# A change to a kernel

A Trainium2 kernel in raw Bass. Each change is traced through the code before it is run; then its result is given, and at the end why.

## The inputs

From the reference program:

~~~python
kernel_name = 'mk_sandwich_d2_jaxref_r8_cc9c5e'
~~~

The reference program's inputs, by name, type and shape:

~~~text
L0_attn_x: float32 [4, 1024, 128]
L0_attn_qkv_w: float32 [128, 384]
L0_attn_qkv_b: float32 [384]
L0_attn_out_w: float32 [128, 128]
L0_attn_out_b: float32 [128]
L0_attn_g_attn: float32 [128]
L0_attn_b_attn: float32 [128]
L0_attn_g1: float32 [128]
L0_attn_b1: float32 [128]
L0_attn_g2: float32 [128]
L0_attn_b2: float32 [128]
L0_attn_w_ctx: float32 [128, 128]
L0_attn_w_x: float32 [128, 128]
L0_attn_b_inl: float32 [128]
L0_attn_ff_w1: float32 [128, 512]
L0_attn_ff_b1: float32 [512]
L0_attn_ff_w2: float32 [512, 128]
L0_attn_ff_b2: float32 [128]
L0_ffn_Wg: float32 [128, 8]
L0_ffn_bg: float32 [8]
L0_ffn_W1: float32 [8, 128, 512]
L0_ffn_b1: float32 [8, 512]
L0_ffn_W2: float32 [8, 512, 128]
L0_ffn_b2: float32 [8, 128]
L1_attn_norm_w: float32 [128]
L1_attn_norm_b: float32 [128]
L1_attn_in_proj_w: float32 [128, 512]
L1_attn_conv_w: float32 [256, 4]
L1_attn_conv_b: float32 [256]
L1_attn_x_proj_w: float32 [256, 96]
L1_attn_dt_proj_w: float32 [64, 256]
L1_attn_dt_proj_b: float32 [256]
L1_attn_A_log: float32 [256, 16]
L1_attn_D_param: float32 [256]
L1_attn_out_proj_w: float32 [256, 128]
L1_ffn_g_info: float32 [12, 2, 128]
L1_ffn_W_qkv: float32 [128, 384]
L1_ffn_W_proj: float32 [128, 128]
L1_ffn_b_proj: float32 [128]
~~~

## The kernel

This version passes the check below. Parts that the changes do not touch are left out, as marked.

~~~python
from contextlib import ExitStack
import concourse.bass as bass
from concourse import mybir
F32 = mybir.dt.float32
BF16 = mybir.dt.bfloat16
I32 = mybir.dt.int32
ALU = mybir.AluOpType
ACT = mybir.ActivationFunctionType
AX = mybir.AxisListType
P = 128
B, S, D = 4, 1024, 128
CH = 512
H, HD = 16, 8
SCALE = float(HD) ** -0.5
GH = 4
GROUPS = B * H // GH
# ... lines 17 to 19 left out
R_MASK = NS * HD
HR = R_MASK + 2
# ... lines 22 to 24 left out
QT = S // P
REG = 5
XQ = 32
FF = 512
E = 8
DI, DS, DR, KC = 256, 16, 64, 4
# ... lines 31 to 41 left out
def build(nc, a, out):
    scratch_q = nc.dram_tensor("scratch_q", [B * H, HR, S], BF16).ap()
    scratch_k = nc.dram_tensor("scratch_k", [B * H, HR, S], BF16).ap()
    ROWS = B * S + (E - 1) * P
    scratch_xs, scratch_ys = (nc.dram_tensor(name, [ROWS, D], F32).ap() for name in ("scratch_xs", "scratch_ys"))
# ... lines 47 to 50 left out
    with ExitStack() as ctx:
        def sb(name, shape, dt=F32):
            return ctx.enter_context(nc.sbuf_tensor(name, shape, dt))
        phase_sems = []
        def sem(name):
            phase_sems.append(nc.alloc_semaphore(name))
            return phase_sems[-1]
# ... lines 58 to 65 left out
        early = ("cols", "qkv_w", "v_bias", "ident", "mean_w", "centre_w", "head_sel", "head_back")
        halves = (("ident_h", "ident_b"), ("mask_qk_h", "mask_qk"), ("mask_kq_h", "mask_kq"))
        for name, shape, dt in (
# ... lines 69 to 74 left out
                ("ident", [P, P], F32), ("mean_w", [P, P], F32), ("centre_w", [P, P], F32),
                ("head_sel", [P, H], F32), ("head_back", [H, P], F32), ("sim_sum", [H, P], F32), ("iota", [P, CH // P, E], F32),
                ("ident_h", [P, 2, P], BF16), ("mask_qk_h", [P, 2, P], BF16), ("mask_kq_h", [P, 2, P], BF16),
                ("exp_sel", [E, E, P], BF16), ("bc_sel", [6 * DS, 2 * DS, P], BF16)):
            w[name] = sb("w_" + name, shape, dt)
        def col(name, i=0):
            at = COLS[name][0] + i
            return w["cols"][:, at:at + 1]
        eps_col = sb("eps_col", [P, 2])
        a_neg = sb("a_neg", [P, CI * DS])
# ... lines 85 to 94 stand in the diff
        ps = ctx.enter_context(nc.psum_tensor("ps", [P, 8, CH], F32))
        def chunks(slot):
            return [work[:, slot, c * CH:(c + 1) * CH] for c in range(2)]
        def bank(c, i):
            return ps[:, 4 * c + i, :]
        XR, DEV, SQ, RSTD, NRM = (chunks(i) for i in range(5))
        TT_ = chunks(10)
        HID = [work[:, 15 + 2 * c:17 + 2 * c, :].rearrange("p a n -> p (a n)").rearrange("p (m n) -> p m n", m=4)
# ... lines 103 to 106 left out
        def parts_at(slot):
            return [work[:, slot:slot + 3, :].rearrange("p a n -> p (a n)")[:, 1536 * c:1536 * (c + 1)].bitcast(BF16)
# ... lines 109 to 111 left out
        CONV = work[:, 17:20, :].rearrange("p a n -> p (a n)")[:, 0:CI * (KC - 1 + S)].rearrange("p (i n) -> p i n", i=CI)
        def norm_sems(tag):
            return {k: sem(f"{tag}_{k}") for k in ("centred", "squared", "var", "log", "rstd", "out", "affine")}
        pair = (SQ, RSTD, [bank(c, 0) for c in range(2)], [bank(c, 3) for c in range(2)])
        def norm_pe(pe, s, n, src, ready, tiles=pair):
            sq, _, centred, var = tiles
            for c in range(len(sq)):
                ready(pe, c)
                nc.tensor.matmul(centred[c], w["centre_w"][:, :], src[c], start=True, stop=True).then_inc(s["centred"], 1)
# ... lines 121 to 139 left out
        def norm_dve(dve, s, n, dst, gain=None, shift=None, tiles=pair):
            _, rstd, centred, _ = tiles
            for c in range(len(rstd)):
                dve.wait_ge(s["rstd"], n + c)
                nc.vector.tensor_tensor(dst[c], centred[c], rstd[c], ALU.mult).then_inc(s["out"], 1)
# ... lines 145 to 148 left out
        def qkv_sems(tag):
            d = {k: sem(f"{tag}_{k}") for k in ("qk", "v", "qk_sb", "part1", "rest", "part2", "part3", "v_kept")}
# ... lines 151 to 173 left out
        def qkv_dve(dve, s, n, b, biased, parts):
            for c in range(2):
                dve.wait_ge(s["v"], n + c)
                dst = v_tok[:, bass.ds(b * S, S)].rearrange("p (g k f) -> p g k f", g=H // GH, k=QT)[:, :, 4 * c:4 * c + 4, :]
                src = bank(c, 3).rearrange("p (k g f) -> p g k f", k=4, g=H // GH)
                if biased:
                    shift = w["v_bias"][:, :].rearrange("p (k g f) -> p g k f", k=4, g=H // GH)
                    ins = nc.vector.tensor_tensor(dst, src, shift, ALU.add)
                else:
                    ins = nc.vector.tensor_scalar(dst, src, 1.0, None, ALU.mult)
# ... lines 184 to 190 left out
        def qkv_store(sp, s, n, b, stored, parts):
            for t in range(3):
                for c in range(2):
                    sp.wait_ge(s[f"part{t + 1}"], n + c)
                    for i, (dram, slots) in enumerate(((scratch_q, SLOTS_Q), (scratch_k, SLOTS_K))):
                        for k, part in enumerate(slots):
                            if part == t:
                                sp.dma_start(dram[bass.ds(b * H, H), k * HD:(k + 1) * HD, c * CH:(c + 1) * CH],
# ... lines 199 to 205 stand in the diff
        KP = [work[:, 7 + i, :].bitcast(BF16).rearrange("p (r n) -> p r n", r=2) for i in range(NB)]
        VP = [work[:, 10 + i, :].rearrange("p (k j d) -> p k j d", k=QT, j=GH) for i in range(NB)]
        EB = [[work[:, 13 + 2 * i + pr, :].rearrange("p (a n) -> p a n", a=2) for pr in range(2)] for i in range(2)]
        EX = work[:, 18, :].rearrange("p (a n) -> p a n", a=2)
        OS = chunks(17)
        SX = work[:, 20, 0:XQ]
        ZEROS = work[:, 19, :]
        SA = [ps[:, i, :] for i in range(3)]
# ... lines 214 to 234 stand in the diff
            for qh in range(2):
                for kc in range(QT):
                    off = max(0, P * kc - CH * qh) if causal else 0
                    if off < CH:
                        s2.append((qh, kc, off, causal and P * kc >= CH * qh))
                if NX and qh == 0:
                    s2.append(("x", None, 0, False))
            NQ = len(s2)
            lastk = [max(u[1] for u in s2 if u[0] == qh) for qh in range(2)]
            ends = [max(n for n, u in enumerate(s2) if u[0] == o) for o in ([0, "x", 1] if NX else [0, 1])]
            NO = len(ends)
            ex_at, slot_at, regular = [], [], []
            for u in s2:
                ex_at.append(sum(1 if x[0] == "x" else 2 for x in s2[:len(ex_at)]))
                slot_at.append(len(regular) % 2)
# ... lines 250 to 256 stand in the diff
                    m -= 1
                return ex_at[m] + pr + 1 - (NEX if m < 0 else 0)
            def after_values(n):
                if s2[n][0] == "x":
# ... lines 261 to 282 stand in the diff
            def sp_load(sp, gi, p):
# ... lines 284 to 298 stand in the diff
                    sp.dma_start(scratch_x.rearrange("b g p n -> (b g) p n")[gi, :, :], SX).then_inc(o_stored[o], 16)
                else:
                    q = 1 if o else 0
# ... lines 302 to 334 stand in the diff
                            pe.wait_ge(sems["x_half"], gi + 1)
# ... lines 336 to 360 stand in the diff
                        for par in range(2):
                            rows = slice(RT * par, RT * par + HR + 3)
                            for i in range(2):
                                at = XQ * (2 * kc + i)
                                mm = nc.tensor.matmul(SB[0][:, par, at:at + XQ], KP[p][rows, i, kc * P:(kc + 1) * P],
                                                      x_cols(p, 2 * i + par)[rows, :], start=True, stop=True)
                    mm.then_inc(sems["scores2"], 1)
                    return
                for pr in range(2):
                    wait_count(pe, sems["exp_done"], gi, NEX, after_scores(n, pr))
                    for par in range(2):
                        rows = slice(RT * par, RT * par + HR + 3)
                        mm = nc.tensor.matmul(SB[pr][:, par, off:CH], KP[p][rows, pr, kc * P:(kc + 1) * P],
                                              q_cols(p, 2 * pr + par, qh * CH + off, CH - off)[rows, :], start=True, stop=not diag)
                    if diag:
                        for part in range(2):
                            for par in range(2):
                                rows = slice(RT * par, RT * par + RT)
                                cols = P if part else 64
                                mm = nc.tensor.matmul(SB[pr][:, par, off:off + cols], w["ident_h"][rows, part, :],
                                                      w["mask_kq_h"][rows, part, 0:cols], start=False, stop=part == 1)
                    mm.then_inc(sems["scores2"], 1)
            def pe_values(pe, gi, p, n):
                if n == 0:
                    pe.wait_ge(sems["v_ready"], gi + 1)
                qh, kc, off, _ = s2[n]
# ... lines 387 to 389 left out
                if qh == "x":
                    pe.wait_ge(sems["exp_done"], gi * NEX + ex_at[n] + 1)
                    for kc in range(QT):
                        for par in range(2):
                            for i in range(2):
                                at, h = XQ * (2 * kc + i), 2 * i + par
                                mm = nc.tensor.matmul(OB[32 * h:32 * h + 32, 0:XQ], VP[p][:, kc, h, :], EX[:, par, at:at + XQ],
                                                      start=(kc == 0), stop=(kc == QT - 1))
                    mm.then_inc(sems["pv_done"], 1)
                    return
                pe.wait_ge(sems["exp_done"], gi * NEX + ex_at[n] + 2)
                for j in range(GH):
                    src = EB[slot_at[n]][j // 2][:, j % 2, off:CH]
                    mm = nc.tensor.matmul(OB[32 * j:32 * j + 32, off:CH], VP[p][:, kc, j, :], src,
                                          start=(kc == 0), stop=(kc == lastk[qh]))
                mm.then_inc(sems["pv_done"], 1)
            def pe_step(pe, gi, p, k, ahead):
                def maxima(items):
# ... lines 408 to 413 stand in the diff
                    if n + 2 < NQ:
                        pe_scores(pe, gi, p, k, n + 2)
                    elif ahead:
                        pe_scores(pe, gi + 1, (p + 1) % NB, k + (p + 1) // NB, n + 2 - NQ)
                    maxima(plan[2 * n + 1])
            def act_step(act, gi, p, previous):
                for n in range(NQ):
                    qh, _, off, _ = s2[n]
                    wait_count(act, sems["pv_done"], gi, NQ, after_values(n))
                    if qh == "x":
                        act.wait_ge(sems["scores2"], gi * NEX + ex_at[n] + 1)
                        nc.scalar.activation(EX, SB[0], ACT.Exp, scale=SCALE).then_inc(sems["exp_done"], 1)
                    else:
                        for pr in range(2):
                            act.wait_ge(sems["scores2"], gi * NEX + ex_at[n] + pr + 1)
                            nc.scalar.activation(EB[slot_at[n]][pr][:, :, off:CH], SB[pr][:, :, off:CH], ACT.Exp,
                                                 scale=SCALE).then_inc(sems["exp_done"], 1)
                    for o in range(NO - 1):
                        if n == ends[o] + 1:
                            act_copy(act, gi, o)
                    if n == 0 and previous:
                        act_copy(act, gi - 1, NO - 1)
            def act_copy(act, gi, o):
                act.wait_ge(sems["pv_done"], gi * NQ + ends[o] + 1)
# ... lines 438 to 480 stand in the diff
            sems, NO, NX, NQ, NP1, LEAD = (t[n] for n in ("sems", "NO", "NX", "NQ", "NP1", "LEAD"))
            ahead = [min(2, GROUPS - 1 - g) for g in range(GROUPS)]
            v_init, s_w2 = sem(f"{tag}_v_init"), sem(f"{tag}_w")
            s_init = [sem(f"{tag}_init{p}") for p in range(NB)]
            s_xrows = t["s_xrows"]
            with nc.Block() as block:
                @block.sync
                def _(sp):
                    for q in range(NO):
                        sp.sem_inc(t["o_stored"][q], 16)
                    for g in range(NB):
                        sp.wait_ge(s_init[g], 1)
                        t["sp_load"](sp, g, g)
                        if NX:
# ... lines 495 to 501 stand in the diff
                    for g in range(GROUPS):
                        t["sp_step"](sp, g, g % NB, g + 1 < GROUPS, g + NB < GROUPS)
                    if loads:
                        sp.wait_ge(s_w2, 16 * len(loads))
                        sp.wait_ge(v_init, 2 * NB + 1)
                        for at in range(0, ROWS, 8 * P):
                            n = min(8, (ROWS - at) // P)
                            dst = scratch_xs[at:at + n * P, :].rearrange("(p r) d -> p (r d)", p=P)
                            sp.dma_start(dst, ZEROS[:, 0:n * D]).then_inc(s_w2, 16)
                        sp.wait_ge(s_w2, 16 * (len(loads) + (ROWS + 8 * P - 1) // (8 * P)))
                    for q in range(NO):
# ... lines 513 to 522 stand in the diff
                        t["pe_step"](pe, g, g % NB, g // NB + 1, ahead[g])
                @block.scalar
                def _(act):
                    act.preload_act_table_set("natural_log_exp_and_others")
                    for g in range(GROUPS):
                        t["act_step"](act, g, g % NB, g > 0)
                    t["act_copy"](act, GROUPS - 1, NO - 1)
# ... lines 530 to 542 stand in the diff
                    nc.gpsimd.tensor_copy(VP[p][:, :, :, 0:HD], rows).then_inc(sems["v_ready"], 1)
                @block.gpsimd
                def _(pool):
                    for p in range(1, NB):
                        pool.memset(KP[p], 1.0).then_inc(s_init[p], 1)
                    for p in range(NB):
                        pool.memset(VP[p], 0.0).then_inc(v_init, 1)
                        pool.wait_ge(v_init, 2 * p + 1)
                        pool.memset(VP[p][:, :, :, HD:2 * HD], 1.0).then_inc(v_init, 1)
                        pool.wait_ge(v_init, 2 * p + 2)
# ... lines 553 to 561 stand in the diff
        with nc.Block() as block:
            @block.sync
            def _(sp):
                for name in early:
                    dst = w[name][tuple(slice(None) for _ in w[name].shape)]
                    sp.dma_start(dst, a[name]).then_inc(s_w, 16)
                for name, of in halves:
                    for r in (0, RT):
                        src = a[of].rearrange("(h i) n -> i h n", h=2)
                        sp.dma_start(w[name][r:r + RT, :, :], src).then_inc(s_halves, 16)
                sp.wait_ge(s_halves, 16 * 2 * len(halves))
                sp.wait_ge(s_zero, 1)
                for b in range(B):
                    hs = slice(b * H, (b + 1) * H)
                    for dram in (scratch_q, scratch_k):
                        sp.dma_start(dram[hs, R_MASK:HR, :], zero_tile[0:2 * H, :]).then_inc(s_rows0, 16)
                sp.wait_ge(s_rows0, 16 * 2 * B)
            @block.gpsimd
            def _(pool):
# ... lines 581 to 587 stand in the diff
                act.preload_act_table_set("natural_log_exp_and_others")
                act.wait_ge(s_w, 16 * len(early))
                act.wait_ge(s_gate[7], 1)
                nc.scalar.activation(a_neg[:, :], a_neg[:, :],
                                     ACT.Exp).then_inc(s_gate[0], 1)
                nc.scalar.activation(gate_tmp[:, 0:1], col("q_gate"), ACT.Square).then_inc(s_gate[1], 1)
                act.wait_ge(s_gate[2], 1)
                nc.scalar.activation(gate_tmp[0:H, 1:2], ps[0:H, 0, 0:1], ACT.Ln).then_inc(s_gate[3], 1)
# ... lines 596 to 607 left out
            def _(dve):
# ... lines 609 to 614 left out
                nc.vector.tensor_tensor(gate_tmp[:, 3:4], col("q_gate"), ps[:, 1, 0:1], ALU.mult).then_inc(s_gate[6], 1)
# ... lines 616 to 619 left out
        a_norm.update({k: sem(f"a_norm_{k}") for k in ("log2", "rstd2", "out2")})
        RSTD2 = chunks(14)
        a_x = [sem(f"a_x{c}") for c in range(2)]
        a_free, a_turned, a_copied, a_kept, a_centred_read = (
            sem("a_" + k) for k in ("free", "turned", "copied", "kept", "centred_read"))
        a_stored = [[sem(f"a_stored{s}{c}") for c in range(2)] for s in range(2)]
        A_PARTS = [PARTS, parts_at(15)]
        x_dram = a["x"]
        with nc.Block() as block:
            @block.sync
            def _(sp):
                for s in range(2):
                    for c in range(2):
                        sp.sem_inc(a_stored[s][c], 16)
# ... lines 634 to 651 left out
            def _(pe):
                pe.sem_inc(a_free, 2)
                with pe.Fori(0, B) as b:
                    pe.wait_ge(a_centred_read, b + 1)
                    for c in range(2):
                        pe.wait_ge(a_x[c], b * 16 + 16)
                        for t in range(4):
                            mm = nc.tensor.transpose(ps[:, 4 * c, t * P:(t + 1) * P], XIN[c][:, t, :], w["ident"][:, :])
                        mm.then_inc(a_turned, 1)
                        pe.wait_ge(a_turned, b * 2 + c + 1)
                        pe.sem_inc(a_free, 1)
# ... lines 663 to 678 left out
            def _(dve):
                dve.sem_inc(a_centred_read, 1)
                with dve.Fori(0, B // 2) as i:
                    for s in range(2):
# ... lines 683 to 687 left out
                        for c in range(2):
                            dve.wait_ge(a_norm["rstd2"], n + c)
                            nc.vector.tensor_tensor(XN[c], bank(c, 0), RSTD2[c], ALU.mult).then_inc(a_norm["out2"], 1)
# ... lines 691 to 694 left out
                            nc.vector.tensor_tensor(h0[:, bass.ds(b * S + c * CH, CH)], bank(c, 0), RSTD[c],
                                                    ALU.mult).then_inc(a_norm["out"], 1)
                        dve.wait_ge(a_norm["out"], n + 1)
                        dve.sem_inc(a_centred_read, 1)
# ... lines 699 to 701 left out
            def _(pool):
                with pool.Fori(0, B) as b:
                    for c in range(2):
                        pool.wait_ge(a_copied, b * 2 + c + 1)
                        nc.gpsimd.tensor_copy(x_res[:, bass.ds(b * S + c * CH, CH)], XR[c]).then_inc(a_kept, 1)
# ... lines 707 to 720 left out
        g_ol = [sem(f"g_ol{c}") for c in range(C)]
        cs = {k: sem("g_" + k) for k in ("den_log", "den_inv", "ol", "att", "ctx", "xa", "rec", "tanh", "vel", "xs", "xa2", "ffh", "gelu",
                                         "ffy", "xa3", "xr1", "scaled", "factor")}
        cs["drag"] = [sem(f"g_drag{c}") for c in range(C)]
# ... lines 725 to 728 left out
        with nc.Block() as block:
            @block.sync
            def _(sp):
                def load(t):
                    for c in range(C):
                        src = heads_o[t * 2 + c // 2, :, :, (c % 2) * CH:(c % 2 + 1) * CH]
                        sp.dma_start(G_OL[c], src).then_inc(g_ol[c], 16)
                        src = dens_o[t * 2 + c // 2, :, :, (c % 2) * CH:(c % 2 + 1) * CH]
                        sp.dma_start(G_DEN[c], src).then_inc(g_ol[c], 16)
# ... lines 738 to 811 left out
            def _(dve):
                dve.sem_inc(cs["xr1"], C)
                with dve.Fori(0, TR) as t:
# ... lines 815 to 817 left out
                    for c in range(C):
                        dve.wait_ge(cs["den_inv"], n + c)
                        nc.vector.tensor_tensor(G_OL[c], G_OL[c], G_DEN[c], ALU.mult).then_inc(cs["ol"], 1)
# ... lines 821 to 826 left out
                    for s in range(STEPS):
                        k = t * (C * STEPS) + C * s + 1
                        for c in range(C):
# ... lines 830 to 839 left out
                            if s + 1 < STEPS and c % 2 == 0:
                                dve.wait_ge(cs["xs"], k + c)
                                nc.vector.scalar_tensor_tensor(out=G_CW[c], in0=G_GV[c], scalar=0.9, in1=G_XS[c],
                                                               op0=ALU.mult, op1=ALU.subtract).then_inc(cs["drag"][c], 1)
# ... lines 844 to 857 left out
            def _(pool):
                pool.memset(FACTOR, 0.9).then_inc(cs["factor"], 1)
                pool.wait_ge(cs["factor"], 1)
                with pool.Fori(0, TR) as t:
                    for s in range(STEPS - 1):
                        for c in range(1, C, 2):
                            pool.wait_ge(cs["xs"], t * (C * STEPS) + C * s + c + 1)
                            nc.gpsimd.tensor_tensor(G_CW[c], G_GV[c], FACTOR, ALU.mult).then_inc(cs["scaled"], 1)
# ... lines 866 to 874 left out
        def cols_at(slot, n, at=0):
# ... lines 876 to 906 left out
        ms = {k: sem("m_" + k) for k in (
# ... lines 908 to 910 left out
        xb_in = [sem(f"m_xb{i}") for i in range(NX_B)]
        y_out = [sem(f"m_y_out{i}") for i in range(4)]
        fetched = [sem(f"m_fetched{i}") for i in range(TB // 4)]
        with nc.Block() as block:
# ... lines 915 to 929 left out
            def _(pe):
                for t in range(2):
                    src = [x_res[:, (t * C + c) * CH:(t * C + c + 1) * CH] for c in range(C)]
# ... lines 933 to 958 left out
                def turn(i):
# ... lines 960 to 962 left out
                    nc.tensor.transpose(T_PS[i % 2][:, 0:P], XB[i % NX_B][:, 0:D], w["ident"][:, :]).then_inc(ms["block_t"], 1)
# ... lines 964 to 993 left out
                        mm = nc.tensor.transpose(ps[:, k % 4, j * P:(j + 1) * P], Y_TOK[:, 4 * k + j, :], w["ident"][:, :])
                    mm.then_inc(ms["back"], 1)
            @block.scalar
            def _(act):
                act.preload_act_table_set("natural_log_exp_and_others")
                for t in range(2):
                    norm_act(act, ln, t * C + 1, tiles=m_tiles)
                    for c in range(C):
                        act.wait_ge(ms["turned"], t * C + c + 1)
                        dst = v_tok[:, (t * C + c) * CH:(t * C + c + 1) * CH]
                        nc.scalar.copy(dst, m_bank[c][0]).then_inc(ms["x_tok"], 1)
# ... lines 1005 to 1020 left out
            def _(dve):
# ... lines 1022 to 1035 left out
                nc.vector.tensor_reduce(GMAX[:, 0:TB], by_tile(LOGIT), AX.X, ALU.max).then_inc(ms["g_max"], 1)
# ... lines 1037 to 1043 left out
                nc.vector.tensor_reduce(GMIN[:, 0:TB], by_tile(CAND), AX.X, ALU.min).then_inc(ms["g_min"], 1)
# ... lines 1045 to 1049 left out
                nc.vector.tensor_reduce(N_E, by_expert(CNT_PS), AX.X, ALU.add).then_inc(ms["route"], 1)
                nc.vector.tensor_tensor_scan(R_INC, ONES, CNT_PS, 0.0, ALU.mult, ALU.add).then_inc(ms["route"], 1)
# ... lines 1052 to 1056 left out
                nc.vector.tensor_reduce(NB_E, cmp, AX.X, ALU.add).then_inc(ms["route"], 1)
                nc.vector.tensor_tensor(R_T, R_INC, CNT_PS, ALU.subtract).then_inc(ms["route"], 1)
                dve.wait_ge(ms["route"], 5)
                nc.vector.tensor_tensor_scan(END_E, ONES[:, 0:E], NB_E, 0.0, ALU.mult, ALU.add).then_inc(ms["route"], 1)
# ... lines 1061 to 1071 left out
                nc.vector.tensor_tensor(R_PRE, R_T, HOT, ALU.mult).then_inc(ms["route"], 1)
                dve.wait_ge(ms["route"], 11)
                nc.vector.tensor_reduce(POS[:, 0:TB], R_PRE.rearrange("p (e j) -> p j e", e=E), AX.X, ALU.add).then_inc(ms["route"], 1)
# ... lines 1075 to 1080 left out
                nc.vector.tensor_reduce(OWNER, cmp, AX.X, ALU.add).then_inc(ms["route"], 1)
# ... lines 1082 to 1085 left out
                for e in range(E):
                    if e >= 2:
                        dve.wait_ge(ms["bias_ps"], e - 1)
                    nc.vector.tensor_scalar(DIAG[e % 2], w["ident"][:, :], col("moe_b2", e), None, ALU.mult).then_inc(ms["diag"], 1)
# ... lines 1090 to 1097 left out
                for i in range(NBK + 2):
# ... lines 1099 to 1111 left out
                    if i >= 2:
# ... lines 1113 to 1116 left out
                        nc.vector.tensor_scalar(YB[k % 4], YR[k % 3], MV[k % 3][:, 0:1], MV[k % 3][:, 3:4], ALU.subtract,
                                                ALU.mult).then_inc(ms["y_norm"], 1)
# ... lines 1119 to 1123 left out
            def _(pool):
                pool.iota(IOTA_E, [[0, TB], [1, E]], base=0, channel_multiplier=0, allow_small_or_imprecise_dtypes=True).then_inc(ms["consts"], 1)
                pool.iota(TRI_D, [[1, P]], base=0, channel_multiplier=-1, allow_small_or_imprecise_dtypes=True).then_inc(ms["consts"], 1)
                pool.iota(IOTA_B, [[P, TB]], base=0, channel_multiplier=0, allow_small_or_imprecise_dtypes=True).then_inc(ms["consts"], 1)
                pool.iota(IOTA_K, [[1, NBK]], base=0, channel_multiplier=0, allow_small_or_imprecise_dtypes=True).then_inc(ms["consts"], 1)
# ... lines 1129 to 1168 left out
        c_stored = [sem(f"c_stored{c}") for c in range(2)]
        cs = {k: sem("c_" + k) for k in (
# ... lines 1171 to 1175 left out
        with nc.Block() as block:
            @block.sync
            def _(sp):
                for c in range(2):
                    sp.sem_inc(c_stored[c], 16)
# ... lines 1181 to 1225 left out
                            mm = nc.tensor.matmul(ps[:, 4 + 2 * i + c, :], w["ident"][:, :], HC[i][:, c * CH:(c + 1) * CH],
                                                  start=(k == 0), stop=(k == DS - 1))
# ... lines 1228 to 1262 left out
            def _(act):
                for b in range(B):
# ... lines 1265 to 1297 left out
                    for k in range(DS):
                        for i in range(CI):
                            for h in range(2):
                                if k or i:
                                    act.wait_ge(cs["half"], b * (2 * DS * CI) + 4 * k + 2 * i + h - 1)
# ... lines 1303 to 1320 left out
            def _(dve):
                for c in range(2):
                    nc.vector.memset(lim_run[c][:, 0:1], 3.0e38)
                    nc.vector.memset(lim_run[c][:, 1:2], -3.0e38).then_inc(cs["lim"], 1)
                for b in range(B):
# ... lines 1326 to 1328 left out
                    for c in range(2):
                        nc.vector.tensor_scalar(XR[c], x_res[:, cols_of(b, c)], 1.0, None, ALU.mult).then_inc(cs["xr1"], 1)
# ... lines 1331 to 1333 left out
                    for c in range(2):
                        for tap in range(KC):
                            for i in range(CI):
                                k = b * 16 + c * 8 + 2 * tap + i + 1
                                src = CONV[:, i, c * CH + tap:c * CH + tap + CH]
# ... lines 1339 to 1347 left out
                    for c in range(2):
                        dve.wait_ge(cs["xp"], n + c)
                        rows = slice(0, 6 * DS)
                        nc.vector.tensor_copy(B_HI[c], bank(c, 2)[rows, :]).then_inc(cs["bc_hi"], 1)
                        dve.wait_ge(cs["bc_hi"], n + c)
                        nc.vector.scalar_tensor_tensor(out=B_REST[c], in0=B_HI[c], scalar=col("part12")[rows, :],
                                                       in1=bank(c, 2)[rows, :], op0=ALU.mult, op1=ALU.add).then_inc(cs["bc_rest"], 1)
# ... lines 1355 to 1362 left out
                    for c in range(2):
                        at = slice(c * CH, (c + 1) * CH)
                        for i in range(CI):
# ... lines 1366 to 1373 left out
                            nc.vector.tensor_tensor(DU[i][:, at], DL[i][:, at], U[i][:, at], ALU.mult).then_inc(cs["du"], 1)
                    b_rows = ps[:, 0:2, :].rearrange("p a n -> p (a n)")
                    for k in range(DS):
                        at = b * (DS * CI) + 2 * k + 1
                        for i in range(CI):
# ... lines 1379 to 1381 left out
                            if k:
                                dve.wait_ge(cs["half"], 2 * at - 4 + 2 * i)
                            nc.vector.tensor_tensor(DBU[i], DU[i], b_rows, ALU.mult).then_inc(cs["dbu"], 1)
                        for i in range(CI):
# ... lines 1386 to 1389 left out
                            for h in range(2):
                                dve.wait_ge(cs["da"], 2 * at - 1 + 2 * i + h)
                                if h:
                                    dve.wait_ge(cs["half"], 2 * at - 1 + 2 * i)
                                part = slice(h * CH, (h + 1) * CH)
                                nc.vector.tensor_tensor_scan(hs[:, part], DA[h], DBU[i][:, part], hs[:, CH - 1:CH] if h else 0.0,
                                                             ALU.mult, ALU.add).then_inc(cs["half"], 1)
                    dve.wait_ge(cs["y_sum"], b * (DS * CI) + DS * CI)
                    for c in range(2):
# ... lines 1399 to 1403 left out
                        for i in range(CI):
                            dve.wait_ge(cs["yy"], b * 4 + 2 * c + i + 1)
                            nc.vector.tensor_tensor(YT[i][:, at], YT[i][:, at], SZ[i][:, at], ALU.mult).then_inc(cs["yg"], 1)
# ... lines 1407 to 1415 left out
                    for c in range(2):
                        dve.wait_ge(cs["sim_inv"], n + c)
                        nc.vector.tensor_tensor(SIM16[c], bank(c, 1)[0:H, :], RSTD[c][0:H, :], ALU.mult).then_inc(cs["sim_prod"], 1)
                    for c in range(2):
                        dve.wait_ge(cs["sim"], n + c)
                        nc.vector.tensor_scalar(h0[:, cols_of(b, c)], bank(c, 2), 1.0, None, ALU.mult).then_inc(cs["sim_kept"], 1)
# ... lines 1422 to 1447 left out
        with nc.Block() as block:
# ... lines 1449 to 1473 left out
            def _(sp):
                for b in range(0, B, 2):
                    sp.wait_ge(d_regs, b + 2)
                    for k, (dram, row) in enumerate(((scratch_q, R_MASK), (scratch_q, R_MASK + 1), (scratch_k, R_MASK),
                                                     (scratch_k, R_MASK + 1))):
                        dst = dram[b * H:(b + 2) * H, row, :].rearrange("(b h) n -> h b n", b=2)
                        src = mask_rows[32 * k:32 * k + H, b * S:(b + 2) * S].rearrange("h (b n) -> h b n", b=2)
# ... lines 1481 to 1499 left out
        with nc.Block() as block:
            @block.sync
            def _(sp):
# ... lines 1503 to 1505 left out
                for t in range(TRIPS):
                    for c in range(NC):
                        src = heads_o[2 * t + c // 2, :, :, (c % 2) * CH:(c % 2 + 1) * CH]
                        sp.dma_start(F_OL[t][c], src).then_inc(f_ol[t], 16)
                        src = dens_o[2 * t + c // 2, :, :, (c % 2) * CH:(c % 2 + 1) * CH]
# ... lines 1511 to 1579 left out
def kernel(**inputs):
# ... lines 1581 to 1587 left out
    rows = np.arange(6 * DS)
    part = lambda n: np.pad((rows >= n * 2 * DS).astype(f32), (0, P - 6 * DS)).reshape(1, P)
# ... lines 1590 to 1640 left out
~~~

## The check

Each version is built for the chip and then run in the instruction-level simulator with its race detector on. The run must end, and the outputs must be finite and agree with the reference within bounds. A version can fail by a data race, a semaphore race, a deadlock, NaN or inf, wrong values, a read of memory that it has not written, or a refusal by the build. The simulator fills memory that was never written with NaN and refuses most reads of bytes that still belong to an earlier tile. The race detector takes semaphore waits and drains, with what follows from them, as order. Queue order serves between TensorE's matmuls and transposes, except in the row-tile case below; on another engine it does not order a compute instruction's write after an earlier compute instruction's read, whatever the distance. It also counts as data races, when nothing orders them, two engines on one PSUM bank and 32-partition quadrant, reads included; two matmuls from different row tiles of one tiling mode into one bank and quadrant; and two Pool instructions in which different Q7 cores both read or both write the same 16 partitions, the cores being counted from each operand's start partition. A wait on an engine's compute instruction covers its earlier compute instructions. Most reads of SBUF or PSUM bytes last written under another tensor's name are refused, padding included.

## Change 1, to the kernel above

~~~diff
--- before.py
+++ after.py
@@ -85,10 +85,10 @@
         q_gate_sel = sb("q_gate_sel", [P, H])
         gate_tmp = sb("gate_tmp", [P, 4])
         bc_parts = sb("bc_parts", [6 * DS, S], BF16)
-        m_cat = sb("m_cat", [P, 2, 40])
+        m_cat = sb("m_cat", [P, 2, 2, 20])
         m_col = sb("m_col", [P, P])
-        m_neg = sb("m_neg", [40, 2, P])
-        m_parts = sb("m_parts", [40, 3, 3, P], BF16)
+        m_neg = sb("m_neg", [20, 2, 2, P])
+        m_parts = sb("m_parts", [20, 2, 3, 3, P], BF16)
         small = sb("small", [P, 2, 160])
         NWK = 21
         work = sb("work", [P, NWK, S])
@@ -199,7 +199,7 @@
                                              parts[c][:, part, i, :]).then_inc(stored[c], 16)
         STORED = 2 * NS * 16
         NB = 3
-        QW = GH * S + GH * XQ
+        QW = 2 * GH * (CH + XQ)
         RT = 64
         flat = work[:, :, :].rearrange("p a n -> p (a n)")
         QF = [flat[:, i * (QW // 2):(i + 1) * (QW // 2)].bitcast(BF16) for i in range(NB)]
@@ -214,21 +214,27 @@
         SB = [ps[:, 3 + 2 * pr:5 + 2 * pr, :] for pr in range(2)]
         OB = ps[:, 7, :]
         assert 2 * S * 7 >= NB * QW
+        Q_HALF = (0, GH * CH + GH * XQ)
         def q_cols(p, j, at, n):
-            return QF[p][:, j * S + at:j * S + at + n]
+            at = Q_HALF[at // CH] + j * CH + at % CH
+            return QF[p][:, at:at + n]
         def x_cols(p, j):
-            return QF[p][:, GH * S + j * XQ:GH * S + (j + 1) * XQ]
+            return QF[p][:, GH * CH + j * XQ:GH * CH + (j + 1) * XQ]
+        def q_halves(p, j):
+            return QF[p][:, 0:2 * Q_HALF[1]].rearrange("p (h n) -> p h n", h=2)[:, :, j * CH:(j + 1) * CH]
         def attention(tag, causal):
             NX = 0 if causal else 1
-            s1 = []
-            for pr in range(2):
-                for qt in range(QT):
-                    for half in range(2):
-                        width = min(CH, P * (qt + 1) - CH * half) if causal else CH
-                        if width > 0:
-                            s1.append((pr, qt, half, width, causal and width == P * (qt + 1) - CH * half))
-            if NX:
-                s1.append(("x", None, None, CH, False))
+            s1, NI = [], []
+            for qh in range(2):
+                for pr in range(2):
+                    for qt in range(qh * QT // 2, (qh + 1) * QT // 2):
+                        for half in range(2):
+                            width = min(CH, P * (qt + 1) - CH * half) if causal else CH
+                            if width > 0:
+                                s1.append((pr, qt, half, width, causal and width == P * (qt + 1) - CH * half))
+                if NX and qh == 0:
+                    s1.append(("x", None, None, CH, False))
+                NI.append(len(s1) - sum(NI))
             NP1 = len(s1)
             NU = 2 * NP1
             s2 = []
@@ -250,7 +256,7 @@
                 if u[0] != "x":
                     regular.append(len(ex_at) - 1)
             NEX = ex_at[-1] + 2
-            assert len(regular) % 2 == 0 and NU % 3 == 0
+            assert len(regular) % 2 == 0
             def after_scores(n, pr):
                 m = n - 1
                 while s2[m][0] == "x" and pr == 1:
@@ -261,22 +267,46 @@
                     return n - NQ + 1
                 k = regular.index(n) - 2
                 return regular[k] + 1 - (NQ if k < 0 else 0)
-            LEAD = 10
+            cost1 = [2 * (u[3] + 70) for u in s1]
+            cost2 = [200 if u[0] == "x" else CH - u[2] + 70 for u in s2]
+            SPARE = 9600
+            begin = sum(cost2[:s2.index((1, 0, 0, False))]) / sum(cost2)
+            lead_cost = max(sum(cost1[:NI[0]]), sum(cost1) * (1 - begin)) + SPARE
+            LEAD = next(n for n in range(2 * NP1) if sum((cost1 + cost1)[:n]) >= lead_cost)
             plan = [[] for _ in range(2 * NQ)]
-            items = [(1, i) for i in range(LEAD, NP1)] + [None, (1, NP1), None] + [(2, i) for i in range(LEAD)]
-            for n, item in enumerate(items):
-                if item:
-                    plan[n * 2 * NQ // len(items)].append(item)
+            for n in range(NP1):
+                due = sum(cost1[(LEAD + x) % NP1] for x in range(n)) / sum(cost1)
+                slot = next(x for x in range(2 * NQ) if (sum(cost2[:x // 2]) + (x % 2 + 1) * cost2[x // 2] / 2) / sum(cost2) > due)
+                plan[slot].append(divmod(LEAD + n, NP1))
+            RING = NU + 2
+            TURN = 2
+            def part_of(i):
+                return (0, i) if i < NI[0] else (1, i - NI[0])
+            def bank_at(g, i, par):
+                qh, at = part_of(i)
+                return g * RING + qh * (2 * NI[0] + 1) + 2 * at + par + (1 if at else 0)
+            def turn_at(g, qh):
+                return g * RING + 2 * NI[0] + 1 + TURN if qh == 0 else (g + 1) * RING + TURN
+            def bank_free(pe, at):
+                if at < 3:
+                    return
+                g, r = divmod(at - 3, RING)
+                qh, r = (0, r) if r < 2 * NI[0] + 1 else (1, r - 2 * NI[0] - 1)
+                if r == TURN:
+                    if 2 * g + qh > 0:
+                        pe.wait_ge(sems["m_read"], 2 * g + qh)
+                else:
+                    pe.wait_ge(sems["scores1_read"], g * NU + qh * 2 * NI[0] + (r + 1 if r < TURN else r))
             sems = {k: sem(f"{tag}_{k}") for k in (
-                "scores1", "x_half", "scores1_read", "m_ready", "m_turned", "m_chain", "m_split",
+                "scores1", "x_half", "scores1_read", "m_ready", "m_turned", "m_read", "m_chain", "m_split",
                 "v_ready", "scores2", "exp_done", "pv_done", "o_sb")}
             loaded = [sem(f"{tag}_loaded{p}") for p in range(NB)]
             s_xrows = [sem(f"{tag}_xrows{p}") for p in range(NB)]
-            m_rows = [sem(f"{tag}_m_rows{p}") for p in range(NB)]
+            m_rows = [[sem(f"{tag}_m_rows{qh}{p}") for p in range(NB)] for qh in range(2)]
             o_stored = [sem(f"{tag}_o_stored{q}") for q in range(NO)]
             LOAD = 16 * (2 * GH + GH * NX)
             MROWS = 16 * 6
-            NM = 32 + NX
+            NM = [16 + NX, 16]
             def wait_count(engine, s, g, per, value):
                 if g * per + value > 0:
                     engine.wait_ge(s, g * per + value)
@@ -284,15 +314,17 @@
                 for j in range(GH):
                     r = RT * (j % 2)
                     sp.dma_start(KP[p][r:r + HR, j // 2, :], scratch_k[gi * GH + j, :, :]).then_inc(loaded[p], 16)
-                    sp.dma_start(q_cols(p, j, 0, S)[r:r + HR, :], scratch_q[gi * GH + j, :, :]).then_inc(loaded[p], 16)
+                    src = scratch_q[gi * GH + j, :, :].rearrange("r (h n) -> r h n", h=2)
+                    sp.dma_start(q_halves(p, j)[r:r + HR, :, :], src).then_inc(loaded[p], 16)
                     if NX:
                         sp.dma_start(x_cols(p, j)[r:r + R_MASK, :],
                                      scratch_q[gi * GH + j, 0:R_MASK, 0:XQ]).then_inc(loaded[p], 16)
-            def sp_rows(sp, gi, p):
-                sp.wait_ge(sems["m_split"], gi + 1)
+            def sp_rows(sp, gi, p, qh):
+                sp.wait_ge(sems["m_split"], 2 * gi + qh + 1)
                 for t in range(3):
                     for r in (HR + t, RT + HR + t):
-                        sp.dma_start(QF[p][r:r + 1, 0:NM * P], m_parts[0:NM, p, t, :]).then_inc(m_rows[p], 16)
+                        dst = QF[p][r:r + 1, Q_HALF[qh]:Q_HALF[qh] + NM[qh] * P]
+                        sp.dma_start(dst, m_parts[0:NM[qh], qh, p, t, :]).then_inc(m_rows[qh][p], 16)
             def sp_store(sp, gi, o):
                 sp.wait_ge(sems["o_sb"], gi * NO + o + 1)
                 if NX and o == 1:
@@ -302,33 +334,40 @@
                     dst = scratch_o.rearrange("b g p n -> (b g) p n")[gi, :, q * CH:(q + 1) * CH]
                     sp.dma_start(dst, OS[q]).then_inc(o_stored[o], 16)
             def sp_step(sp, gi, p, rows, load):
+                sp_rows(sp, gi, p, 1)
                 for o in range(NO - 1):
                     sp_store(sp, gi, o)
                 if rows:
-                    sp_rows(sp, gi + 1, (p + 1) % NB)
+                    sp_rows(sp, gi + 1, (p + 1) % NB, 0)
                 if load:
                     sp.wait_ge(sems["pv_done"], gi * NQ + NQ)
                     sp_load(sp, gi + NB, p)
                 sp_store(sp, gi, NO - 1)
+            def pe_turn(pe, gi, qh):
+                at = turn_at(gi, qh)
+                bank_free(pe, at)
+                pe.wait_ge(sems["m_ready"], 2 * gi + qh + 1)
+                nc.tensor.transpose(SA[at % 3][:, 0:P], m_col[:, :], w["ident"][:, :]).then_inc(sems["m_turned"], 1)
             def pe_max(pe, gi, p, k, i):
-                base = gi * (NU + 1)
                 if i == 0:
                     pe.wait_ge(loaded[p], k * LOAD)
-                if i == NP1:
-                    pe.wait_ge(sems["scores1_read"], base + NU - 1)
-                    pe.wait_ge(sems["m_ready"], gi + 1)
-                    nc.tensor.transpose(SA[0][:, 0:P], m_col[:, :], w["ident"][:, :]).then_inc(sems["m_turned"], 1)
-                    return
+                if i == 1 and gi > 0:
+                    pe_turn(pe, gi - 1, 1)
+                if i == NI[0] + 1:
+                    pe_turn(pe, gi, 0)
                 pr, qt, half, width, diag = s1[i]
+                ring = [bank_at(gi, i, par) for par in range(2)]
+                dst2 = [SA[at % 3] for at in ring]
                 if pr == "x":
                     pe.wait_ge(s_xrows[p], 16 * GH)
-                    pe.wait_ge(sems["scores1_read"], base + 1 + 2 * i - 1)
+                    for at in ring:
+                        bank_free(pe, at)
                     for first in range(2):
                         for half in range(2):
                             par = half if first else 1 - half
                             rows = slice(RT * par, RT * par + HR)
                             for j in (par, par + 2):
-                                mm = nc.tensor.matmul(SA[(2 * i + half) % 3][32 * j:32 * j + XQ, :], x_cols(p, j)[rows, :],
+                                mm = nc.tensor.matmul(dst2[half][32 * j:32 * j + XQ, :], x_cols(p, j)[rows, :],
                                                       KP[p][rows, j // 2, half * CH:(half + 1) * CH], start=True, stop=True)
                         if first == 0:
                             mm.then_inc(sems["x_half"], 1)
@@ -336,25 +375,22 @@
                     mm.then_inc(sems["scores1"], 1)
                     return
                 for par in range(2):
-                    u = 2 * i + par
-                    pe.wait_ge(sems["scores1_read"], base + 1 + max(0, u - 2))
+                    bank_free(pe, ring[par])
                     rows = slice(RT * par, RT * par + HR)
-                    dst = SA[u % 3]
-                    mm = nc.tensor.matmul(dst[:, 0:width], q_cols(p, 2 * pr + par, qt * P, P)[rows, :],
+                    mm = nc.tensor.matmul(dst2[par][:, 0:width], q_cols(p, 2 * pr + par, qt * P, P)[rows, :],
                                           KP[p][rows, pr, half * CH:half * CH + width], start=True, stop=not diag)
                 if diag:
                     for part in range(2):
                         for par in range(2):
-                            dst = SA[(2 * i + par) % 3]
                             rows = slice(RT * par, RT * par + RT)
                             at = width - P + 64 * part
-                            mm = nc.tensor.matmul(dst[:, at:width], w["ident_h"][rows, part, :], w["mask_qk_h"][rows, part, 64 * part:P],
+                            mm = nc.tensor.matmul(dst2[par][:, at:width], w["ident_h"][rows, part, :], w["mask_qk_h"][rows, part, 64 * part:P],
                                                   start=False, stop=part == 1)
                 mm.then_inc(sems["scores1"], 1)
             def pe_scores(pe, gi, p, k, n):
-                if n == 0:
-                    pe.wait_ge(m_rows[p], k * MROWS)
                 qh, kc, off, diag = s2[n]
+                if kc == 0:
+                    pe.wait_ge(m_rows[qh][p], k * MROWS)
                 if qh == "x":
                     wait_count(pe, sems["exp_done"], gi, NEX, after_scores(n, 0))
                     for kc in range(QT):
@@ -408,6 +444,8 @@
                     for d, i in items:
                         if d <= ahead:
                             pe_max(pe, gi + d, (p + d) % NB, k + (p + d) // NB, i)
+                        elif gi + d == GROUPS and i == 0:
+                            pe_turn(pe, GROUPS - 1, 1)
                 for n in range(NQ):
                     pe_values(pe, gi, p, n)
                     maxima(plan[2 * n])
@@ -438,43 +476,47 @@
                 act.wait_ge(o_stored[o], gi * 16 + 16)
                 dst, src = (SX, OB[:, 0:XQ]) if NX and o == 1 else (OS[1 if o else 0], OB)
                 nc.scalar.copy(dst, src).then_inc(sems["o_sb"], 1)
-            def dve_max(dve, gi, p, i):
-                if i == NP1:
-                    dve_rows(dve, gi, p)
-                    return
+            def dve_max(dve, gi, i):
                 dve.wait_ge(sems["scores1"], gi * NP1 + i + 1)
                 pr, qt, half, width, _ = s1[i]
+                qh, at = part_of(i)
                 for par in range(2):
                     if pr == "x":
-                        dst = m_cat[:, par, 32:33]
+                        dst = m_cat[:, 0, par, 16:17]
                     else:
-                        at = QT * (2 * pr + par) + qt
-                        dst = m_cat[:, half, at:at + 1]
-                    nc.vector.tensor_reduce(dst, SA[(2 * i + par) % 3][:, 0:width], AX.X,
+                        c = QT // 2 * (2 * pr + par) + qt % (QT // 2)
+                        dst = m_cat[:, qh, half, c:c + 1]
+                    nc.vector.tensor_reduce(dst, SA[bank_at(gi, i, par) % 3][:, 0:width], AX.X,
                                             ALU.max).then_inc(sems["scores1_read"], 1)
-            def dve_rows(dve, gi, p):
-                dve.wait_ge(sems["scores1_read"], gi * (NU + 1) + NU + 1)
-                nc.vector.tensor_tensor(m_col[:, 0:NM], m_cat[:, 0, 0:NM], m_cat[:, 1, 0:NM],
-                                        ALU.max).then_inc(sems["m_ready"], 1)
-                dve.wait_ge(sems["m_turned"], gi + 1)
-                nc.vector.tensor_scalar(m_neg[:, 0, :], SA[0][0:40, 0:P], -1.0, None,
-                                        ALU.mult).then_inc(sems["scores1_read"], 1)
-                k = gi * 3
-                dve.wait_ge(sems["scores1_read"], (gi + 1) * (NU + 1) + 1)
-                nc.vector.tensor_copy(m_parts[:, p, 0, :], m_neg[:, 0, :]).then_inc(sems["m_chain"], 1)
-                dve.wait_ge(sems["m_chain"], k + 1)
-                nc.vector.tensor_tensor(m_neg[:, 1, :], m_neg[:, 0, :], m_parts[:, p, 0, :],
+                if at == 0 and gi + qh > 0:
+                    dve_turned(dve, gi - 1 + qh, 1 - qh)
+                if at == NI[qh] - 1:
+                    dve.wait_ge(sems["scores1_read"], gi * NU + 2 * i + 2)
+                    nc.vector.tensor_tensor(m_col[:, 0:NM[qh]], m_cat[:, qh, 0, 0:NM[qh]], m_cat[:, qh, 1, 0:NM[qh]],
+                                            ALU.max).then_inc(sems["m_ready"], 1)
+            def dve_turned(dve, gi, qh):
+                dve.wait_ge(sems["m_turned"], 2 * gi + qh + 1)
+                nc.vector.tensor_scalar(m_neg[:, qh, 0, :], SA[turn_at(gi, qh) % 3][0:20, 0:P], -1.0, None,
+                                        ALU.mult).then_inc(sems["m_read"], 1)
+            def pool_split(pool, gi, p, qh):
+                k = 3 * (2 * gi + qh)
+                pool.wait_ge(sems["m_read"], 2 * gi + qh + 1)
+                nc.gpsimd.tensor_copy(m_parts[:, qh, p, 0, :], m_neg[:, qh, 0, :]).then_inc(sems["m_chain"], 1)
+                pool.wait_ge(sems["m_chain"], k + 1)
+                nc.gpsimd.tensor_tensor(m_neg[:, qh, 1, :], m_neg[:, qh, 0, :], m_parts[:, qh, p, 0, :],
                                         ALU.subtract).then_inc(sems["m_chain"], 1)
-                dve.wait_ge(sems["m_chain"], k + 2)
-                nc.vector.tensor_copy(m_parts[:, p, 1, :], m_neg[:, 1, :]).then_inc(sems["m_chain"], 1)
-                dve.wait_ge(sems["m_chain"], k + 3)
-                nc.vector.tensor_tensor(m_parts[:, p, 2, :], m_neg[:, 1, :], m_parts[:, p, 1, :],
+                pool.wait_ge(sems["m_chain"], k + 2)
+                nc.gpsimd.tensor_copy(m_parts[:, qh, p, 1, :], m_neg[:, qh, 1, :]).then_inc(sems["m_chain"], 1)
+                pool.wait_ge(sems["m_chain"], k + 3)
+                nc.gpsimd.tensor_tensor(m_parts[:, qh, p, 2, :], m_neg[:, qh, 1, :], m_parts[:, qh, p, 1, :],
                                         ALU.subtract).then_inc(sems["m_split"], 1)
-            def dve_step(dve, gi, p, ahead):
+            def dve_step(dve, gi, ahead):
                 for n in range(NQ):
                     for d, i in plan[2 * n] + plan[2 * n + 1]:
                         if d <= ahead:
-                            dve_max(dve, gi + d, (p + d) % NB, i)
+                            dve_max(dve, gi + d, i)
+                        elif gi + d == GROUPS and i == 0:
+                            dve_turned(dve, GROUPS - 1, 1)
             return dict(locals())
         def run_attention(tag, causal, loads=()):
             t = attention(tag, causal)
@@ -495,7 +537,7 @@
                             for j in range(GH):
                                 r = RT * (j % 2) + R_MASK
                                 sp.dma_start(x_cols(g, j)[r:r + 2, :], a["x_rows"]).then_inc(s_xrows[g], 16)
-                    t["sp_rows"](sp, 0, 0)
+                    t["sp_rows"](sp, 0, 0, 0)
                     for name in loads:
                         dst = w[name][tuple(slice(None) for _ in w[name].shape)]
                         sp.dma_start(dst, a[name]).then_inc(s_w2, 16)
@@ -513,10 +555,8 @@
                         sp.wait_ge(t["o_stored"][q], 16 * (GROUPS + 1))
                 @block.tensor
                 def _(pe):
-                    for i in range(NP1 + 1):
-                        t["pe_max"](pe, 0, 0, 1, i)
                     for i in range(LEAD):
-                        t["pe_max"](pe, 1, 1, 1, i)
+                        t["pe_max"](pe, i // NP1, i // NP1, 1, i % NP1)
                     for n in range(2):
                         t["pe_scores"](pe, 0, 0, 1, n)
                     for g in range(GROUPS):
@@ -530,13 +570,10 @@
                 @block.vector
                 def _(dve):
                     nc.vector.memset(KP[0], 1.0).then_inc(s_init[0], 1)
-                    dve.sem_inc(sems["scores1_read"], 1)
-                    for i in range(NP1 + 1):
-                        t["dve_max"](dve, 0, 0, i)
                     for i in range(LEAD):
-                        t["dve_max"](dve, 1, 1, i)
+                        t["dve_max"](dve, i // NP1, i % NP1)
                     for g in range(GROUPS):
-                        t["dve_step"](dve, g, g % NB, ahead[g])
+                        t["dve_step"](dve, g, ahead[g])
                 def pool_v(pool, gi, p):
                     rows = v_tok[:, bass.ds(gi * (QT * GH * HD), QT * GH * HD)].rearrange(
                         "p (k j d) -> p k j d", k=QT, j=GH)
@@ -553,9 +590,12 @@
                     pool.memset(ZEROS, 0.0).then_inc(v_init, 1)
                     for g in range(NB):
                         pool_v(pool, g, g)
-                    for g in range(NB, GROUPS):
-                        pool.wait_ge(sems["pv_done"], (g - NB + 1) * NQ)
-                        pool_v(pool, g, g % NB)
+                    for g in range(GROUPS):
+                        t["pool_split"](pool, g, g % NB, 0)
+                        if 0 < g <= GROUPS - NB:
+                            pool.wait_ge(sems["pv_done"], g * NQ)
+                            pool_v(pool, g + NB - 1, (g - 1) % NB)
+                        t["pool_split"](pool, g, g % NB, 1)
         s_w, s_halves, s_zero = sem("s_w"), sem("s_halves"), sem("s_zero")
         s_gate, s_rows0 = [sem(f"s_gate{i}") for i in range(8)], sem("s_rows0")
         zero_tile = work[:, 1, :].bitcast(BF16)[:, 0:S]
@@ -581,7 +621,7 @@
                 pool.memset(zero_tile, 0.0).then_inc(s_zero, 1)
                 pool.memset(eps_col[:, 0:1], EPS).then_inc(s_zero, 1)
                 pool.memset(eps_col[:, 1:2], EPS * EPS).then_inc(s_zero, 1)
-                pool.memset(m_cat[:, :, :], -3.0e38)
+                pool.memset(m_cat[:, :, :, :], -3.0e38)
                 pool.memset(m_col[:, :], 0.0)
             @block.scalar
             def _(act):
~~~

### Trace

1. The hunks, in order.
 - m_cat, m_neg and m_parts gain a query-half axis, 20 wide. QW becomes 4352.
 - q_cols, x_cols and q_halves place each half separately, with x after half 0.
 - s1 is ordered by query half. LEAD and plan come from costs, and a ring of three PSUM banks gets turn positions.
 - m_read and m_rows[qh] are new. sp_load and sp_rows store per half.
 - pe_turn, dve_turned and pool_split replace the `i == NP1` item. The prologue loops and the Pool loop change, and so does the memset rank.

2. Layout. QW = 2·4·(512+32) = 4352 bf16, or 2176 fp32. Three buffers take 6528 fp32 of the 7168 below slot 7, where KP starts. Half 0 of q is 0:2048, x is 2048:2176 and half 1 is 2176:4224. `q_halves` views 0:4352 as two runs of 2176 and takes j·512 in each, so loads miss the x columns and the preset x rows. The row maxima use `c = QT // 2 * (2 * pr + par) + qt % (QT // 2)`. Column c times 128 equals j·512 + (qt%4)·128, which is q's order. Column 16 gives 2048, the x block. `NM[qh] * P` is 17·128 = 2176 for noncausal half 0 and 2048 otherwise, which fits exactly. The per-partition growth is about 3.3 KiB, and the left-out allocations prevent a total.

3. Is every m byte initialised? m_cat is preset to -3e38 and m_col to 0. In causal half 0, `m_cat[:, 0, 1, :]` is never written by that attention, as the old half 1 was not for qt < 4. The transpose covers all 128 columns of m_col, and DVE reads partitions 0:20. All of them are finite, and only NM rows are sent out.

4. Numbers, causal. NI = [8, 16], NP1 = 24, sum(cost1) = 6240+15552 = 21792. cost2 totals 5448 and begin = 1560/5448. lead_cost = 15552+9600 = 25152. The first 24 items give 21792 and five more give 3516, so LEAD = 29. The plan runs (1,5)..(1,23),(2,0)..(2,4). Noncausal: NI = [17, 16], NP1 = 33, each item 1164, lead_cost = 19788+9600 = 29388, LEAD = 26. The plan runs (0,26)..(0,32),(1,0)..(1,25). The last slot's fraction is 1.0 against due < 1, so `next` always finds one.

5. Do the bank positions leave gaps or overlap? In a part, item 0 holds 0 and 1, the turn holds 2, item 1 holds 3 and 4. Part lengths 2·NI+1 add up to NU+2 = RING. turn_at(0,0) = 2·NI[0]+3, position 2 of part 1, and turn_at(g,1) is position 2 of the next group. PE issues the turn before item 1, in ring order. The DVE reads item 0 and then calls dve_turned, the same order.

6. Is each bank freed by the right count? Group 0, at = 3 looks at r = 0 and waits scores1_read 1; at = 4 waits 2. At = 5 finds r = TURN with 2g+qh = 0, an unused position, so no wait is needed. At = 6 looks at r = 3 and waits 3, which is item 1's first read. In part 1, the bank after turn(0,0) waits m_read 1. Group 1's at = RING looks at r = 2·NI[1]-2 and waits NU-2, correct because r-1 is that read's zero-based index. Every PE overwrite therefore follows the DVE's read, and the bank-conflict suspicion closes.

7. The x item. `bank_free` covers both ring banks. Its second set of matmuls, from the other row tiles, still waits x_half gi+1. DVE's par equals PE's half in bank_at, and both results go to column 16.

8. m_cat and m_col on the DVE queue: can a write pass an earlier read? The tensor_tensor waits `gi * NU + 2 * i + 2`, all reductions so far. It increments m_ready, PE waits that and turns, and DVE waits m_turned in dve_turned. That comes at item 0 of the next part, before its m_col write and before m_cat of the same half is reused a group later. Write after read is ordered by semaphores.

9. m_neg: DVE writes `m_neg[:, qh, 0, :]` for g+1 while Pool may still read g's. Nothing on DVE waits on Pool directly. The indirect chain is m_split → sp_rows → m_rows[qh][p] → PE's wait at `kc == 0` → turn → m_turned → DVE.
 - Causal: turn(1,0) is at item (1,9), beyond the prologue's 29, so after scores(0,0) waited m_rows[0]. turn(g+1,1) is at (2,1), late in step g. m_rows[1] is waited at scores n = 4, issued in step g at n = 2.
 - Noncausal: turn(g+1,0) is (1,18) in step g. turn(g+1,1) falls in step g+1, after step g's scores n = 9.
 The chain holds in both. It also orders Pool's rewrite of `m_neg[:, qh, 1, :]`, through m_read.

10. Pool chain. k = 3(2g+qh): three m_chain increments per split, waits k+1, k+2 and k+3, then m_split. All operands are SBUF from partition 0, so a core keeps its partitions and PSUM is not touched; the Trainium skill bars GpSimd from PSUM. m_parts for buffer p returns at g+3. By then PE waited both m_rows semaphores of g, and the load of g+3 waited pv_done of g, so the DMA reads are finished.

11. Deadlock. Noncausal needs m_rows[1] of g at step n = 7. Item (1,1) is n = 8 of the plan, due 8/33, slot 7, so turn(g,1) comes at n = 3. Then Pool's split(g,1) waits pv_done g·NQ, the end of g-1, already reached. turn(g+1,0) is the plan's item 25, around n = 12, before scores(g+1,0) at n = 15. SP stores outputs 0 and x before rows, and both copies occur by n = 9. Causal turn(g,1) precedes step g. Group g+2's load is issued in sp_step g-1 after pv_done of g-1, before the (2,i) items need it. pool_v(g+2) comes after that same pv_done, in time for step g+2.

12. The end. The plan has one i = 0 item: causal (2,0) fires the elif at GROUPS-2, noncausal (1,0) at GROUPS-1. PE and DVE apply the same test, so turn(GROUPS-1,1) occurs once. In the noncausal case it comes before scores n = 9. sp_step GROUPS-1 consumes its rows.

13. Counts of loads. LOAD stays 2·GH + GH·NX DMAs, and MROWS is six per half on separate semaphores, with PE's waits between refills. Removing the initial scores1_read increment agrees with the counts in step 6.

14. No fault emerges. The riskiest new access is DVE's reuse of m_neg while Pool splits, closed by PE's `pe.wait_ge(m_rows[qh][p], k * MROWS)`. The remaining doubt is in left-out semaphore and space totals. The forecast is a pass.

Verdict before the run: it passes the check (chance of passing: 88 in 100).

### Result

The version passed the check. It also gave the right result on a Trainium2 chip.

## Why change 1 passed

A near version failed with a data race:

~~~text
RaceCondition: Single-core race (core 0)
WRITE(m_neg) without proper synchronization with prior op READ(m_neg) which is Pool instruction #32, but this WRITE is only synchronized with Pool instructions through #18.
Prior Instruction I-9364 :  PL TensorTensor wait:S[b_m_chain]>=1 out=[dt.float32@m_neg_set+128:[[256, 20], [1, 128]]] in=[dt.float32@m_neg_set:[[256, 20], [1, 128]], dt.bfloat16@m_parts_set:[[2304, 20], [1, 128]]] op=AluOpType.subtract  update:S[b_m_chain]++1
[cut]
~~~

From that version to this one:

~~~diff
--- before.py
+++ after.py
@@ -88,5 +88,5 @@
         m_cat = sb("m_cat", [P, 2, 2, 20])
         m_col = sb("m_col", [P, P])
-        m_neg = sb("m_neg", [20, 2, P])
+        m_neg = sb("m_neg", [20, 2, 2, P])
         m_parts = sb("m_parts", [20, 2, 3, 3, P], BF16)
         small = sb("small", [P, 2, 160])
@@ -497,17 +497,17 @@
             def dve_turned(dve, gi, qh):
                 dve.wait_ge(sems["m_turned"], 2 * gi + qh + 1)
-                nc.vector.tensor_scalar(m_neg[:, 0, :], SA[turn_at(gi, qh) % 3][0:20, 0:P], -1.0, None,
+                nc.vector.tensor_scalar(m_neg[:, qh, 0, :], SA[turn_at(gi, qh) % 3][0:20, 0:P], -1.0, None,
                                         ALU.mult).then_inc(sems["m_read"], 1)
             def pool_split(pool, gi, p, qh):
                 k = 3 * (2 * gi + qh)
                 pool.wait_ge(sems["m_read"], 2 * gi + qh + 1)
-                nc.gpsimd.tensor_copy(m_parts[:, qh, p, 0, :], m_neg[:, 0, :]).then_inc(sems["m_chain"], 1)
+                nc.gpsimd.tensor_copy(m_parts[:, qh, p, 0, :], m_neg[:, qh, 0, :]).then_inc(sems["m_chain"], 1)
                 pool.wait_ge(sems["m_chain"], k + 1)
-                nc.gpsimd.tensor_tensor(m_neg[:, 1, :], m_neg[:, 0, :], m_parts[:, qh, p, 0, :],
+                nc.gpsimd.tensor_tensor(m_neg[:, qh, 1, :], m_neg[:, qh, 0, :], m_parts[:, qh, p, 0, :],
                                         ALU.subtract).then_inc(sems["m_chain"], 1)
                 pool.wait_ge(sems["m_chain"], k + 2)
-                nc.gpsimd.tensor_copy(m_parts[:, qh, p, 1, :], m_neg[:, 1, :]).then_inc(sems["m_chain"], 1)
+                nc.gpsimd.tensor_copy(m_parts[:, qh, p, 1, :], m_neg[:, qh, 1, :]).then_inc(sems["m_chain"], 1)
                 pool.wait_ge(sems["m_chain"], k + 3)
-                nc.gpsimd.tensor_tensor(m_parts[:, qh, p, 2, :], m_neg[:, 1, :], m_parts[:, qh, p, 1, :],
+                nc.gpsimd.tensor_tensor(m_parts[:, qh, p, 2, :], m_neg[:, qh, 1, :], m_parts[:, qh, p, 1, :],
                                         ALU.subtract).then_inc(sems["m_split"], 1)
             def dve_step(dve, gi, ahead):
~~~

The easiest break was reuse of `m_neg`. DVE fills it in `dve_turned` while Pool still reads it in `pool_split`, and no Pool semaphore is waited on by DVE. Order comes through `m_split`, the row DMAs, PE's `pe.wait_ge(m_rows[qh][p], k * MROWS)`, the transpose and `m_turned`.

The near version kept one `m_neg` for both halves. In the causal schedule LEAD is 29, so turn(0,1), at prologue item 25, runs before the first `pe_scores` waits for `m_rows`. DVE could then overwrite `m_neg[:, 0, :]` during the first split. The message names a Pool TensorTensor waiting `S[b_m_chain]>=1`, which is the second instruction of split(0,0). The writer is likely `dve_turned(dve, 0, 1)`, and `b` is likely the causal attention.

With `[20, 2, 2, P]` and `m_neg[:, qh, 0, :]`, that write goes to other bytes. The next write to half 0 is turn(1,0), at item (1,9), issued after scores(0,0) waited `m_rows[0]`. Half 1 is rewritten at turn(1,1), item (2,1), after the `m_rows[1]` wait at scores n = 4. The noncausal order also holds.

The deciding rule comes from the message and the check: a write must be ordered after another engine's earlier read. The skill's statement that engines synchronise only through semaphores agrees.

The trace in hindsight. The forecast was right. Step 9 decided it: it found the missing direct wait and closed it through `m_rows`, per half and for both schedules. It did not say that the second half's buffer is what lets turn(0,1) run inside the prologue.

Step 11 has one false number: turn(g+1,0) "around n = 12". Plan item 25 is due at 25/33 of 9512, about 7206. The first slot whose end exceeds that is 26, ending at 7475, so n = 13. That is still before n = 15, so the deadlock argument stands.

The left-out space totals of steps 2 and 14 and the semaphore doubt are settled by the pass. The chip result is also right.

To carry over. When work on a shared scratch buffer moves to another engine and the producer runs ahead, trace the path from the last read back to the producer's next write, in the prologue as well as the steady loop. If the path begins at a later wait, check that each part in flight has its own copy.
